# Second layer's edge pipeline: fewer semaphore waits in the aggregation, the time gate and the one-hot masks

A Trainium2 kernel in raw Bass, reviewed for correctness before it was run.

## The reference

~~~python
import numpy as np
import jax
import jax.numpy as jnp
def _softmax(x, axis=-1):
    return jax.nn.softmax(x, axis=axis)
def _gelu(x):
    return jax.nn.gelu(x, approximate=True)
def _silu(x):
    return jax.nn.silu(x)
def _sigmoid(x):
    return jax.nn.sigmoid(x)
def _layernorm(x, axis=-1, eps=1e-05):
    m = jnp.mean(x, axis=axis, keepdims=True)
    v = jnp.var(x, axis=axis, keepdims=True)
    return (x - m) / jnp.sqrt(v + eps)
def _scatter_add(tgt, idx, src, axis=0):
    return tgt.at[idx].add(src)
def _segment_sum(src, seg, n):
    return jax.ops.segment_sum(src, seg, n)
kernel_name = 'mk_gnn_preln_d2_gnn_r8_42a9e3'
def setup_inputs(seed: int=0):
    np.random.seed(seed)
    _w = jnp.asarray
    def _rec_inputs():
        import jax
        import jax.numpy as jnp
        _gk = jax.random.key(seed)
        x = -0.000202 + 1 * jax.random.normal(jax.random.fold_in(_gk, 1), (6250, 128), jnp.float32)
        _s = jax.random.randint(jax.random.fold_in(_gk, 2), (50000,), 0, 6250, jnp.int32)
        _d = jax.random.randint(jax.random.fold_in(_gk, 3), (50000,), 0, 6250, jnp.int32)
        _loop = jnp.arange(6250, dtype=jnp.int32)
        src = jnp.concatenate([_s, _d, _loop])
        dst = jnp.concatenate([_d, _s, _loop])
        _o = jnp.argsort(dst, stable=True)
        src = src[_o]
        dst = dst[_o]
        edge_attr_64 = 0.000102155 + 1.00015 * jax.random.normal(jax.random.fold_in(_gk, 12), (106250, 64), jnp.float32)
        edge_weight = jax.random.uniform(jax.random.fold_in(_gk, 14), (106250,), jnp.float32, 0.0, 0.999999)
        return (x, src, dst, edge_attr_64, edge_weight)
    x, src, dst, edge_attr_64, edge_weight = _rec_inputs()
    def _L0_gnn_setup():
        import jax, jax.numpy as jnp
        import numpy as np
        N, E, F_IN, H, C = (6250, 100000, 128, 4, 32)
        NEG_SLOPE = 0.2
        key = jax.random.key(seed)
        k1, k2, k3, k4, k5, k6, k7 = jax.random.split(key, 7)
        nodes = jax.random.normal(k1, (N, F_IN), dtype=jnp.float32)
        senders = jax.random.randint(k2, (E,), 0, N, dtype=jnp.int32)
        receivers = jax.random.randint(k3, (E,), 0, N, dtype=jnp.int32)
        W = jax.random.normal(k4, (F_IN, H * C), dtype=jnp.float32) / np.sqrt(F_IN)
        b_lin = jnp.zeros((H * C,), dtype=jnp.float32)
        alpha = jax.random.normal(k5, (1, H, 2 * C), dtype=jnp.float32)
        bias = jnp.zeros((H * C,), dtype=jnp.float32)
        return {'nodes': nodes, 'senders': senders, 'receivers': receivers, 'W': W, 'b_lin': b_lin, 'alpha': alpha, 'bias': bias}
    _L0_gnn_all = _L0_gnn_setup()
    _L0_gnn_in = {k: v for k, v in _L0_gnn_all.items() if k in ('W', 'b_lin', 'alpha', 'bias')}
    del _L0_gnn_all
    def _L1_gnn_setup():
        import jax, jax.numpy as jnp
        import numpy as np
        N_NODES = 12500
        N_EDGES = 62500
        IN_CH = 128
        EDGE_CH = 64
        def _glorot(key, shape):
            fan_in, fan_out = (shape[0], shape[1])
            lim = (6.0 / (fan_in + fan_out)) ** 0.5
            return jax.random.uniform(key, shape, jnp.float32, -lim, lim)
        key = jax.random.key(seed)
        ks = jax.random.split(key, 14)
        x = jax.random.normal(ks[0], (N_NODES, IN_CH), jnp.float32)
        edge_index = jax.random.randint(ks[1], (2, N_EDGES), 0, N_NODES, jnp.int64)
        edge_attr = jax.random.normal(ks[2], (N_EDGES, EDGE_CH), jnp.float32)
        timestamps = jax.random.uniform(ks[3], (N_EDGES,), jnp.float32)
        We1 = _glorot(ks[4], (EDGE_CH, 2 * EDGE_CH))
        be1 = jnp.zeros((2 * EDGE_CH,), jnp.float32)
        We2 = _glorot(ks[5], (2 * EDGE_CH, IN_CH))
        be2 = jnp.zeros((IN_CH,), jnp.float32)
        Wt = _glorot(ks[6], (1, IN_CH))
        bt = jnp.zeros((IN_CH,), jnp.float32)
        Wn1 = _glorot(ks[7], (2 * IN_CH, IN_CH))
        bn1 = jnp.zeros((IN_CH,), jnp.float32)
        Wn2 = _glorot(ks[8], (IN_CH, IN_CH))
        bn2 = jnp.zeros((IN_CH,), jnp.float32)
        return {'x': x, 'edge_index': edge_index, 'edge_attr': edge_attr, 'timestamps': timestamps, 'We1': We1, 'be1': be1, 'We2': We2, 'be2': be2, 'Wt': Wt, 'bt': bt, 'Wn1': Wn1, 'bn1': bn1, 'Wn2': Wn2, 'bn2': bn2}
    _L1_gnn_all = _L1_gnn_setup()
    _L1_gnn_in = {k: v for k, v in _L1_gnn_all.items() if k in ('We1', 'be1', 'We2', 'be2', 'Wt', 'bt', 'Wn1', 'bn1', 'Wn2', 'bn2')}
    del _L1_gnn_all
    return {'x': x, 'src': src, 'dst': dst, 'edge_attr_64': edge_attr_64, 'edge_weight': edge_weight, 'L0_gnn_W': _L0_gnn_in['W'], 'L0_gnn_b_lin': _L0_gnn_in['b_lin'], 'L0_gnn_alpha': _L0_gnn_in['alpha'], 'L0_gnn_bias': _L0_gnn_in['bias'], 'L1_gnn_We1': _L1_gnn_in['We1'], 'L1_gnn_be1': _L1_gnn_in['be1'], 'L1_gnn_We2': _L1_gnn_in['We2'], 'L1_gnn_be2': _L1_gnn_in['be2'], 'L1_gnn_Wt': _L1_gnn_in['Wt'], 'L1_gnn_bt': _L1_gnn_in['bt'], 'L1_gnn_Wn1': _L1_gnn_in['Wn1'], 'L1_gnn_bn1': _L1_gnn_in['bn1'], 'L1_gnn_Wn2': _L1_gnn_in['Wn2'], 'L1_gnn_bn2': _L1_gnn_in['bn2']}
def reference(x, src, dst, edge_attr_64, edge_weight, L0_gnn_W, L0_gnn_b_lin, L0_gnn_alpha, L0_gnn_bias, L1_gnn_We1, L1_gnn_be1, L1_gnn_We2, L1_gnn_be2, L1_gnn_Wt, L1_gnn_bt, L1_gnn_Wn1, L1_gnn_bn1, L1_gnn_Wn2, L1_gnn_bn2):
    import jax
    import jax.numpy as jnp
    def _L0_gnn_ref(nodes, senders, receivers, W, b_lin, alpha, bias):
        import jax, jax.numpy as jnp
        import numpy as np
        N, E, F_IN, H, C = (6250, 100000, 128, 4, 32)
        NEG_SLOPE = 0.2
        n = nodes.shape[0]
        x = nodes @ W + b_lin
        loop = jnp.arange(n, dtype=senders.dtype)
        snd = jnp.concatenate([senders, loop])
        rcv = jnp.concatenate([receivers, loop])
        sent = x[snd]
        recvd = x[rcv]
        feat = jnp.concatenate([sent, recvd], axis=1).reshape(-1, H, 2 * C)
        logits = jnp.sum(feat * alpha, axis=-1)
        logits = jax.nn.leaky_relu(logits, negative_slope=NEG_SLOPE)
        seg_max = jax.ops.segment_max(logits, rcv, num_segments=n)
        e = jnp.exp(logits - seg_max[rcv])
        denom = jax.ops.segment_sum(e, rcv, num_segments=n)
        att = e / denom[rcv]
        msgs = att[:, :, None] * sent.reshape(-1, H, C)
        out = jax.ops.segment_sum(msgs, rcv, num_segments=n)
        out = out.reshape(-1, H * C)
        out = out + bias
        return out
    def _L1_gnn_ref(x, edge_index, edge_attr, timestamps, We1, be1, We2, be2, Wt, bt, Wn1, bn1, Wn2, bn2):
        import jax, jax.numpy as jnp
        import numpy as np
        N_NODES = 12500
        N_EDGES = 62500
        IN_CH = 128
        EDGE_CH = 64
        def _glorot(key, shape):
            fan_in, fan_out = (shape[0], shape[1])
            lim = (6.0 / (fan_in + fan_out)) ** 0.5
            return jax.random.uniform(key, shape, jnp.float32, -lim, lim)
        ts = timestamps[:, None]
        ef = jax.nn.relu(edge_attr @ We1 + be1) @ We2 + be2
        tw = jax.nn.sigmoid(ts @ Wt + bt)
        ef = ef * tw
        row, col = (edge_index[0], edge_index[1])
        combined = jnp.concatenate([x[row], ef], axis=1)
        msg = jax.nn.relu(combined @ Wn1 + bn1) @ Wn2 + bn2
        out = jax.ops.segment_sum(msg, col, num_segments=x.shape[0])
        return out + x
    edge_index = jnp.stack([src, dst])
    h = jnp.maximum(_layernorm(x, axis=-1), 0.0)
    x = x + _L0_gnn_ref(h, src, dst, L0_gnn_W, L0_gnn_b_lin, L0_gnn_alpha, L0_gnn_bias)
    h = jnp.maximum(_layernorm(x, axis=-1), 0.0)
    x = x + _L1_gnn_ref(h, edge_index, edge_attr_64, edge_weight, L1_gnn_We1, L1_gnn_be1, L1_gnn_We2, L1_gnn_be2, L1_gnn_Wt, L1_gnn_bt, L1_gnn_Wn1, L1_gnn_bn1, L1_gnn_Wn2, L1_gnn_bn2)
    return x
_drawn_inputs = setup_inputs
def setup_inputs(seed=0):
    import zlib
    import numpy as np
    out = dict(_drawn_inputs(seed))
    spreads = {'L0_gnn_b_lin': (0.0, 0.1),
     'L0_gnn_bias': (0.0, 0.1),
     'L1_gnn_be1': (0.0, 0.32),
     'L1_gnn_be2': (0.0, 0.1),
     'L1_gnn_bt': (0.0, 0.64),
     'L1_gnn_bn1': (0.0, 0.1),
     'L1_gnn_bn2': (0.0, 0.1)}
    factors = {'edge_weight': 8.0, 'L1_gnn_Wt': 6.954}
    for name, (base, spread) in spreads.items():
        noise = np.random.default_rng([zlib.crc32(name.encode()), seed]).standard_normal(out[name].shape)
        drawn = base * np.exp(spread * noise) if base else spread * noise
        out[name] = jnp.asarray(drawn.astype(out[name].dtype))
    for name, factor in factors.items():
        out[name] = (out[name] * factor).astype(out[name].dtype)
    return out
~~~

## The kernel before

This version passed the check below.

Parts that the change does not touch are left out, as marked.

~~~python
from contextlib import ExitStack
import concourse.bass as bass
from concourse import mybir
from concourse.alu_op_type import AluOpType as ALU
P = 128
N = 6250
E = 106250
CH = 128
EC = 64
HEADS = 4
HC = CH // HEADS
SH = 2
NB = (N + P - 1) // P
NPAD = NB * P
UA = 3
UNITS_A = -(-NB // UA)
X_PARTS = [(0, 1), (1, 2), (2, 4), (4, 6), (6, 8), (8, 11), (11, 14), (14, UNITS_A)]
UB = 4
UNITS = -(-NB // UB)
TG = 4
GE = TG * P
RG = 8
HALF = RG // 2
GROUPS = -(-E // (GE * RG)) * RG
TILES = GROUPS * TG
ROUNDS = GROUPS // RG
EPAD = TILES * P
RT = RG * TG
ACCW = (N + P + P - 1) // P * P
BIG = 1.0e38
EPS = 1e-5
LCOL = 5
RW = CH + SH
FW = CH + HEADS
Q4 = P // TG
RING = 3 * RG
SPAN_SIZES = [HALF] + [RG] * (ROUNDS - 1) + [HALF]
SPANS = [(sum(SPAN_SIZES[:r]), z) for r, z in enumerate(SPAN_SIZES)]
TURNS = len(SPANS)
RAW_TURNS = 2
WCOL = 4 * SH * (RT + 2)
CARRY = WCOL + 2 * SH * (RT + 2)
RAW = sum(SPAN_SIZES[:RAW_TURNS]) * TG
WORK = UNITS_A + RAW // UA
ZERO_PARTS = 5
LINE_TILES = []
LINE_STEP = 12
# ... lines 48 to 51 left out
PROJ_SLOTS = 3
LINE_SLOTS = 3
ACT_BATCH = 16
ACT_TURNS = 2
ACT_ROUND = P // ACT_TURNS
ACT_TILES0 = []
SHORT = E // P
EMPTY = range(SHORT, TILES)
BATCH = 16
ENDS = [max(0, N - max(0, E - (g + 1) * GE)) // P if g < GROUPS - 1 else NB for g in range(GROUPS)]
FIRST_END = next(g for g in range(GROUPS) if ENDS[g] > 0)
PARTS = GROUPS - FIRST_END
CUTS = [0] + ENDS[FIRST_END:]
assert all(0 < y - x <= TG for x, y in zip(CUTS, CUTS[1:]))
ROW1, ROW2 = 4 * RW, 4 * CH
SHORT_LINE, ACT_LINE = len(LINE_TILES), len(LINE_TILES) + 1
FETCHED = ACT_LINE + len(ACT_TILES0)
LAST, CLOSE = TURNS - 1, TURNS - 2
STAGES = [0, SPANS[LAST][0] - FIRST_END, PARTS]
assert STAGES == [0, 9, 13] and SPANS[CLOSE][1] == RG
EARLY = range(GROUPS - 6, GROUPS)
PART_SLOTS = 4
GP_MIXES = range(2, STAGES[1])
ACT_BEAT = (6, 5, 5)
ACT_STEP = P // sum(ACT_BEAT) * len(ACT_BEAT)
ACT_TILES = []
# ... lines 78 to 81 left out
def gnn_layers(nc, a, out, table1, table2, table3):
    fp32, i32, u8 = mybir.dt.float32, mybir.dt.int32, mybir.dt.uint8
    ACT = mybir.ActivationFunctionType
    AX = mybir.AxisListType
    ds = bass.ds
    ctx = ExitStack()
    with ctx:
        ctx.enter_context(nc.allow_non_contiguous_dma(reason="columns of 128 numbers"))
        def sb(name, shape, dt=fp32, st=ctx):
            return st.enter_context(nc.sbuf_tensor(name, shape, dt))
# ... lines 92 to 105 left out
        def sem(name):
            return ctx.enter_context(nc.semaphore(name))
        pair = [ctx.enter_context(nc.psum_tensor(f"pair{n}", [P, 2, 512], fp32)) for n in range(2)]
        upper = [ctx.enter_context(nc.psum_tensor(f"bank{n}", [P, 512], fp32)) for n in range(4, 8)]
# ... lines 110 to 124 left out
        eps_col = sb("eps_col", [P, 1])
        dst_rel = sb("dst_rel", [P, TILES])
        dst_first = sb("dst_first", [1, TILES], i32)
        index = sb("index", [P, TILES], i32)
# ... lines 129 to 134 left out
        with ExitStack() as st:
# ... lines 136 to 147 left out
            IN_PAIR = 2 * TILES // P
# ... lines 149 to 243 left out
            def per_head(v, u, n):
                return v[:, blocks_of(u), 0:n].unsqueeze(3).broadcast_to([P, spread_of(u), n, HC])
            def block_rows(b, u):
                return b[:, 0:spread_of(u) * P].rearrange("p (m c) -> p m c", c=CH)
# ... lines 248 to 303 left out
            def rows_of(n, end):
                if n in LINE_TILES or n in ACT_TILES0:
                    return row_of(n).unsqueeze(1)
                return rows0[:, n % (RING * TG):n % (RING * TG) + end - n, :]
            def parts_after(r):
# ... lines 309 to 425 left out
            def first_vector(dve):
# ... lines 427 to 460 left out
                def evacuate(w):
# ... lines 462 to 464 left out
                    dve.wait_ge(projected, w + 1)
                    dve.tensor_tensor(given(w), product(w), bias_ext[:, 0:width(w)].unsqueeze(1).broadcast_to([P, size(w), width(w)]),
                                      ALU.add).then_inc(rows_done, 1)
                    dve.wait_ge(rows_done, w + 1)
# ... lines 469 to 481 left out
                dve.wait_ge(dst_in, 16 * 2)
                dve.tensor_tensor(dst_rel[:, :], dst_int[:, :], first_all[:, :], ALU.subtract).then_inc(rel_done, 1)
                dve.wait_ge(bias_in, 16)
                dve.wait_ge(set_done, 5 + 2 * SH + 3 * len(sizes))
# ... lines 486 to 492 left out
                def penalties(r):
# ... lines 494 to 506 left out
                    note(dve.tensor_scalar(tail_pen[0:n, :], here, line[0:n, P + 1:], -BIG, ALU.not_equal, ALU.mult))
                    note(dve.tensor_tensor(same[:, :], line[0:1, 0:1], line[0:1, 1:2], ALU.is_equal))
                def keep_row_penalties(r):
                    dve.wait_ge(pen_turned, r + 1)
# ... lines 511 to 547 left out
                def mask(n):
                    dve.tensor_scalar(mask_of(n), iota_row[:, :], dst_rel[:, n:n + 1], None, ALU.is_equal).then_inc(early_ready if n // TG in EARLY else oh0, 1)
                def add(n, v):
                    if n:
# ... lines 552 to 554 left out
                def scale_rows(r, g):
                    k = g * TG - SPANS[r][0] * TG
                    for n, end in scale_parts(g):
                        i = k + n - g * TG
                        mine = rows_of(n, end)[:, :, 0:SH * HC].rearrange("p t (h c) -> p t h c", c=HC)
                        dve.tensor_tensor(mine, mine, edge_w[:, r % 2, i:i + end - n, 0:SH].unsqueeze(3).broadcast_to([P, end - n, SH, HC]), ALU.mult).then_inc(scaled_v, 1)
                def open_scaling(r):
                    dve.wait_ge(ew_ready, 2 * (r + 1))
# ... lines 563 to 612 left out
                def shares(i):
# ... lines 614 to 616 left out
                    dve.tensor_tensor(den[:, s, 0:SH], sums_t[:, s, 0:SH], sum_scale[:, s, 0:SH], ALU.mult).then_inc(b_chain, 1)
                    link(dve.tensor_tensor(den[:, s, SH:], sums_t[:, s, SH:SH + 1].broadcast_to([P, m, SH]), sum_scale[:, s, SH:], ALU.mult))
                    linked[0] += 1
                    dve.wait_ge(b_chain, linked[0])
# ... lines 621 to 1031 left out
        with ExitStack() as st:
# ... lines 1033 to 1057 left out
            normed1 = ef[:, :, :].rearrange("p k (m c) -> p k m c", c=CH)
            pre = sb("pre", [P, 2, TG, P], st=st)
            msg = sb("msg", [P, 2, TG, P], st=st)
            b_in, cleared, moments_done, mean1, std_done1, rstd_done, norm1, hrelu1, turned1_s, relu1_s, proj1, rows1 = (
                sem(n) for n in ("b_in", "cleared", "moments_done", "mean1", "std_done1", "rstd_done", "norm1", "hrelu1", "turned1_s", "relu1_s", "proj1", "rows1"))
            tail1_in = sem("tail1_in")
            table1_out = [sem(f"table1_out{q}") for q in range(PROJ_SLOTS)]
            gathered = [sem(f"gathered{k}") for k in range(RG1)]
            w1_in, base1, oh1, h1, r1, h2, gt, efd, z1, radd, r2, agg1, acc1 = (
                sem(n) for n in ("w1_in", "base1", "oh1", "h1", "r1", "h2", "gt", "efd", "z1", "radd", "r2", "agg1", "acc1"))
            ea_in = [sem(f"ea_in{h}") for h in range(2)]
            ts_in = [sem(f"ts_in{h}") for h in range(2)]
            line1_in = [sem(f"line1_in{h}") for h in range(LINE_SLOTS)]
            lines1_in, offsets1_ready, line_added = sem("lines1_in"), sem("offsets1_ready"), sem("line_added")
            f_done, o_done, o_out = sem("f_done"), sem("o_done"), sem("o_out")
            act_in = [sem(f"act_in{h}") for h in range(2)]
            def upto(u):
                return min(u * UB, NB)
            def blocks(u):
                return slice(upto(u), upto(u + 1))
            def each(u):
                return range(upto(u), upto(u + 1))
            def members(u):
                return len(each(u)) if u < UNITS else UB
            def before(u):
                return sum(members(v) for v in range(u))
            def held(u):
                return slice(u * UB, u * UB + members(u))
            def taken1(u):
                return x_rows[:, blocks(u), :] if u < UNITS else rows[:, u - UNITS]
            def normed_of(u):
                return feat[:, blocks(u), 0:CH] if u < UNITS else normed1[:, u % 2]
            def given1(u):
                return proj[:, u % PROJ_SLOTS, 0:members(u), :] if u < UNITS else rows[:, u - UNITS]
            def psum_rows(b, u):
                return b[:, 0:members(u) * P].rearrange("p (m c) -> p m c", c=CH)
            def line_of(g):
                return LINE_TILES1.index(g * TG) if g * TG in LINE_TILES1 else None
            def act_line_of(g):
                return ACT_TILES.index(g * TG) if g * TG in ACT_TILES else None
            def fetched(g):
                return 16 * sum(n not in LINE_TILES1 and n not in ACT_TILES and n not in EMPTY
                                for v in range(g % RG1, g + 1, RG1) for n in range(v * TG, (v + 1) * TG))
            def closed(i):
                return slice(CUTS[i], CUTS[i + 1])
            def edges(g):
                return slice(g % HALF * GE, (g % HALF + 1) * GE)
            def second_sync(sp):
                sp.dma_start(bn1_all[:, :], a["bn1"].partition_broadcast(P)).then_inc(b_in, 16)
                sp.dma_start(wn1a[:, :], a["Wn1"][0:CH, :]).then_inc(b_in, 16)
                sp.dma_start(we1[:, :], a["We1"]).then_inc(w1_in, 16)
                sp.dma_start(we2[:, :], a["We2"]).then_inc(w1_in, 16)
                sp.dma_start(wn1b[:, :], a["Wn1"][CH:, :]).then_inc(w1_in, 16)
                for col, name in ((be1, "be1"), (be2, "be2"), (bt, "bt")):
                    sp.dma_start(col[:, :], a[name].rearrange("(c o) -> c o", o=1)).then_inc(w1_in, 16)
                sp.dma_start(wt[:, :], a["Wt"].rearrange("o c -> c o")).then_inc(w1_in, 16)
                sp.dma_start(offsets1[:, :], a["src_lines1"]).then_inc(lines1_in, 16)
                def load(q):
                    e0 = q * HALF * GE
                    if q >= 2:
                        sp.wait_ge(h1, HALF * (q - 1))
                        sp.wait_ge(gt, HALF * (q - 1))
                    sp.dma_start(ea[:, q % 2, :], a["ea_t"][:, e0:e0 + HALF * GE]).then_inc(ea_in[q % 2], 16)
                    sp.dma_start(ts[:, q % 2, :], a["ts"][e0:e0 + HALF * GE].partition_broadcast(P)).then_inc(ts_in[q % 2], 16)
                def line(j, o):
                    for q, v in enumerate(offsets_of(sp, "line1_", offsets1, j, o, BATCH)):
                        sp.dma_start(octets(rows_y[o + q:o + q + 1, j % LINE_SLOTS, :]), row_at(sp, bytes2, v, ROW2)).then_inc(line1_in[j % LINE_SLOTS], 16)
                def tail():
                    sp.wait_ge(radd, SHORT // TG - RG1 + 1)
                    for o in range(0, E % P, BATCH):
                        fill = min(BATCH, E % P - o)
                        for q, v in enumerate(offsets_of(sp, "line1_", offsets1, SHORT_LINE1, o, fill)):
                            sp.dma_start(octets(rows[o + q:o + q + 1, SHORT // TG % RG1, SHORT % TG, :]), row_at(sp, bytes2, v, ROW2)).then_inc(tail1_in, 16)
                def rows_of(table, u):
                    return table[upto(u) * P:upto(u + 1) * P, :].rearrange("(b p) c -> p b c", p=P)
                load(0)
                load(1)
                for u in range(UNITS):
                    sp.wait_ge(rows1, u + 1)
                    sp.dma_start(rows_of(table2, u), given1(u)).then_inc(table1_out[u % PROJ_SLOTS], 16)
                sp.wait_ge(offsets1_ready, 1)
                for q in range(PROJ_SLOTS):
                    sp.wait_ge(table1_out[q], 16 * len(range(q, UNITS, PROJ_SLOTS)))
                loaded = 2
                for j, n in enumerate(LINE_TILES1):
                    if j >= LINE_SLOTS:
                        sp.wait_ge(radd, LINE_TILES1[j - LINE_SLOTS] // TG + 1)
                    for b, o in enumerate(range(0, P, BATCH)):
                        if loaded * HALF < GROUPS and (loaded - 1) * HALF <= (j * LINE_STEP + b * LINE_STEP * BATCH // P):
                            load(loaded)
                            loaded += 1
                        line(j, o)
                for q in range(loaded, GROUPS // HALF):
                    if q == GROUPS // HALF - 1:
                        tail()
                    load(q)
                for i in range(PARTS):
                    b0, b1 = CUTS[i], CUTS[i + 1]
                    full = min(b1, N // P)
                    sp.wait_ge(o_done, i + 1)
                    sp.dma_start(out[b0 * P:full * P, :].rearrange("(b p) c -> p b c", p=P), x_rows[:, b0:full, :]).then_inc(o_out, 16)
                    if full < b1:
                        sp.dma_start(out[full * P:N, :], x_rows[0:N - full * P, full, :]).then_inc(o_out, 16)
                sp.wait_ge(o_out, 16 * (PARTS + 1))
            def second_gpsimd(gp):
                def gather(g, table):
                    for t in range(TG):
                        n = g * TG + t
                        if n not in LINE_TILES1 and n not in ACT_TILES and n not in EMPTY:
                            gp.indirect_dma_start(rows[:, g % RG1, t, :], None, table,
                                                  bass.IndirectOffsetOnAxis(index[:, n:n + 1], 0)).then_inc(gathered[g % RG1], 16)
                gp.wait_ge(x1_out, 16 * PARTS)
                for g in range(RAW1):
                    gather(g, table3)
                for q in range(PROJ_SLOTS):
                    gp.wait_ge(table1_out[q], 16 * len(range(q, UNITS, PROJ_SLOTS)))
                for g in range(RAW1, GROUPS):
                    if g >= RG1:
                        gp.wait_ge(radd, g - RG1 + 1)
                    gather(g, table2)
            def skewed(parts, after=None):
                for s in range(GROUPS + 3):
                    for lag, part_of in parts:
                        if 0 <= s - lag < GROUPS:
                            part_of(s - lag)
                    if after:
                        after(s)
            def second_tensor(pe):
                def turn(u):
                    pe.wait_ge(hrelu1, before(u + 1))
                    if u >= 2:
                        pe.wait_ge(relu1_s, u - 1)
                    for j in range(members(u)):
                        last = pe.transpose(bank[2 + u % 2][:, j * P:(j + 1) * P], normed_of(u)[:, j, :], ident[:, :])
                    last.then_inc(turned1_s, 1)
                def project(u):
                    pe.wait_ge(relu1_s, u + 1)
                    if u >= 2:
                        pe.wait_ge(rows1, u - 1)
                    for j in range(members(u)):
                        last = pe.matmul(bank[4 + u % 2][:, j * P:(j + 1) * P], turned1[:, u % 2, j * P:(j + 1) * P], wn1a[:, :], start=True, stop=True)
                    last.then_inc(proj1, 1)
                pe.wait_ge(b_in, 16 * 2)
                for u in range(WORK1 + 1):
                    if u < WORK1:
                        turn(u)
                    if u >= 1:
                        project(u - 1)
                pe.wait_ge(w1_in, 16 * 7)
                def first_product(g):
                    if g % HALF == 0:
                        pe.wait_ge(ea_in[g // HALF % 2], 16 * (g // RG + 1))
                    pe.matmul(bank[g % 2][:, :], we1[:, :], ea[:, g // HALF % 2, edges(g)], start=True, stop=True).then_inc(h1, 1)
                def second_product(g):
                    pe.wait_ge(r1, g + 1)
                    pe.matmul(bank[2 + g % 2][:, :], we2[:, :], hidden[:, g % 2], start=True, stop=True).then_inc(h2, 1)
                def third_product(g):
                    pe.wait_ge(efd, g + 1)
                    if g == 0:
                        pe.wait_ge(rows1, WORK1)
                    for t in range(TG):
                        last = pe.matmul(bank[4 + g % 2][:, t * P:(t + 1) * P], ef[:, g % 2, t * P:(t + 1) * P], wn1b[:, :], start=True, stop=True)
                    last.then_inc(z1, 1)
                def aggregate(g):
                    pe.wait_ge(r2, g + 1)
                    pe.wait_ge(oh1, g + 1)
                    if g >= 2:
                        pe.wait_ge(acc1, (g - 1) * TG)
                    if g >= FIRST_END + 2:
                        pe.wait_ge(o_done, g - FIRST_END - 1)
                    for t in range(TG):
                        last = pe.matmul(bank[6 + g % 2][:, t * P:(t + 1) * P], msg[:, g % 2, t, :], onehot[:, g % 2, t, :], start=True, stop=True)
                    last.then_inc(agg1, 1)
                def last_product(s):
                    g = s - 4
                    if g < FIRST_END:
                        return
                    pe.wait_ge(acc1, (g + 1) * TG)
                    for j, b in enumerate(range(CUTS[g - FIRST_END], CUTS[g - FIRST_END + 1])):
                        last = pe.matmul(bank[6 + g % 2][:, j * P:(j + 1) * P], acc[:, b * P:(b + 1) * P], wn2[:, :], start=True, stop=True)
                    last.then_inc(f_done, 1)
                skewed(((0, first_product), (1, second_product), (2, third_product), (3, aggregate)), last_product)
                last_product(GROUPS + 3)
            def second_scalar(act):
                def clear(u):
                    act.wait_ge(s_t, u + 1)
                    act.activation(acc[:, CUTS[u] * P:CUTS[u + 1] * P].rearrange("p (m c) -> p m c", c=P),
                                   iota_row[:, :].unsqueeze(1).broadcast_to([P, spread_of(u), P]), ACT.Copy, scale=0.0).then_inc(cleared, 1)
                def root(u):
                    act.wait_ge(mean1, before(u + 1))
                    act.activation(std1[:, held(u)], mean_var[:, held(u), 1:2].rearrange("p b o -> p (b o)"), ACT.Sqrt,
                                   bias=eps_col[:, 0:1]).then_inc(std_done1, 1)
                def normalize(u):
                    act.wait_ge(norm1, u + 1)
                    if u >= UNITS + 2:
                        act.wait_ge(turned1_s, u - 1)
                    for j in range(members(u)):
                        at = u * UB + j
                        act.activation(normed_of(u)[:, j, :], taken1(u)[:, j, :], ACT.Relu, scale=rstd1[:, at:at + 1],
                                       bias=shift1[:, at:at + 1]).then_inc(hrelu1, 1)
                def keep(u):
                    act.wait_ge(turned1_s, u + 1)
                    if u >= 2:
                        act.wait_ge(proj1, u - 1)
                    m = members(u) * P
                    act.copy(turned1[:, u % 2, 0:m], bank[2 + u % 2][:, 0:m]).then_inc(relu1_s, 1)
                act.activation(std1[:, WORK1 * UB:], eps_col[:, :], ACT.Sqrt).then_inc(cleared, 1)
                for u in range(PARTS):
                    clear(u)
                root(0)
                root(1)
                normalize(0)
                for s in range(1, WORK1 + 1):
                    if s + 1 < WORK1:
                        root(s + 1)
                    if s < WORK1:
                        normalize(s)
                    keep(s - 1)
                act.wait_ge(w1_in, 16 * 7)
                def relu_hidden(g):
                    act.wait_ge(h1, g + 1)
                    act.activation(hidden[:, g % 2], bank[g % 2][:, :], ACT.Relu, bias=be1[:, 0:1]).then_inc(r1, 1)
                def time_gate(g):
                    if g % HALF == 0:
                        act.wait_ge(ts_in[g // HALF % 2], 16 * (g // RG + 1))
                    if g >= 2:
                        act.wait_ge(efd, g - 1)
                    act.activation(gate[:, g % 2], ts[:, g // HALF % 2, edges(g)], ACT.Sigmoid, bias=bt[:, 0:1], scale=wt[:, 0:1]).then_inc(gt, 1)
                def relu_message(g):
                    act.wait_ge(radd, g + 1)
                    act.activation(msg[:, g % 2], pre[:, g % 2], ACT.Relu).then_inc(r2, 1)
                held_offsets = []
                act.wait_ge(offsets1_ready, 1)
                for q in range(PROJ_SLOTS):
                    act.wait_ge(table1_out[q], 16 * len(range(q, UNITS, PROJ_SLOTS)))
                def fetch(s):
                    j, k = divmod(s, ACT_STEP)
                    if j >= len(ACT_TILES):
                        return
                    if k == 0 and j >= 2:
                        act.wait_ge(radd, ACT_TILES[j - 2] // TG + 1)
                    turn, beat = divmod(k, len(ACT_BEAT))
                    o = turn * sum(ACT_BEAT)
                    if beat == 0:
                        held_offsets[:] = offsets_of(act, "line2_", offsets1, ACT_LINE1 + j, o, sum(ACT_BEAT))
                    for q in range(sum(ACT_BEAT[:beat]), sum(ACT_BEAT[:beat + 1])):
                        act.dma_start(octets(rows_z[o + q:o + q + 1, j % 2, :]), row_at(act, bytes2, held_offsets[q], ROW2)).then_inc(act_in[j % 2], 16)
                skewed(((0, relu_hidden), (0, time_gate), (2, relu_message)), fetch)
            def second_vector(dve):
                def statistics(u):
                    if u < UNITS:
                        last_unit = next(i for i in range(PARTS) if CUTS[i + 1] >= upto(u + 1))
                        if last_unit >= GP_MIXES.stop:
                            dve.wait_ge(gp_mixed, len(GP_MIXES))
                        wait_mixed(dve, last_unit)
                    else:
                        dve.wait_ge(gathered[u - UNITS], 16 * TG)
                    for j in range(members(u)):
                        dve.bn_stats(moments[:, u * UB + j, :], taken1(u)[:, j, :]).then_inc(moments_done, 1)
                    for j in range(members(u)):
                        dve.wait_ge(moments_done, before(u) + j + 1)
                        dve.bn_aggr(mean_var[:, u * UB + j, :], moments[:, u * UB + j, :]).then_inc(mean1, 1)
                def scale(u):
                    dve.wait_ge(std_done1, u + 1)
                    dve.reciprocal(rstd1[:, held(u)], std1[:, held(u)]).then_inc(rstd_done, 1)
                    dve.wait_ge(rstd_done, u + 1)
                    dve.scalar_tensor_tensor(shift1[:, held(u)], mean_var[:, held(u), 0:1].rearrange("p b o -> p (b o)"), -1.0, rstd1[:, held(u)],
                                             ALU.mult, ALU.mult).then_inc(norm1, 1)
                def evacuate(u):
                    dve.wait_ge(proj1, u + 1)
                    if PROJ_SLOTS <= u < UNITS:
                        dve.wait_ge(table1_out[u % PROJ_SLOTS], 16 * (u // PROJ_SLOTS))
                    dve.tensor_tensor(given1(u), psum_rows(bank[4 + u % 2], u), bn1_all[:, :].unsqueeze(1).broadcast_to([P, members(u), CH]),
                                      ALU.add).then_inc(rows1, 1)
                dve.wait_ge(lines1_in, 16)
                dve.tensor_scalar(offsets1[:, :], offsets1[:, :], float(ROW2), None, ALU.mult).then_inc(offsets1_ready, 1)
                dve.wait_ge(b_in, 16 * 2)
                for s in range(WORK1 + 4):
                    if s < WORK1:
                        statistics(s)
                    if 1 <= s <= WORK1:
                        scale(s - 1)
                    if s >= 4:
                        evacuate(s - 4)
                dve.wait_ge(x1_out, 16 * PARTS)
                dve.wait_ge(cleared, PARTS + 1)
                at = {0: first_nodes(dve, "first1_", 0)}
                dve.wait_ge(w1_in, 16 * 7)
                def masks(g):
                    dve.tensor_tensor(onehot[:, g % 2], iota_row[:, :].unsqueeze(1).broadcast_to([P, TG, P]),
                                      dst_rel[:, g * TG:(g + 1) * TG].unsqueeze(2).broadcast_to([P, TG, P]), ALU.is_equal).then_inc(oh1, 1)
                def gated(g):
                    dve.wait_ge(h2, g + 1)
                    dve.wait_ge(gt, g + 1)
                    dve.scalar_tensor_tensor(ef[:, g % 2], bank[2 + g % 2][:, :], be2[:, 0:1], gate[:, g % 2], ALU.add, ALU.mult).then_inc(efd, 1)
                def add_sender(g):
                    dve.wait_ge(z1, g + 1)
                    dve.wait_ge(gathered[g % RG1], fetched(g))
                    if g == SHORT // TG:
                        dve.wait_ge(tail1_in, 16 * (E % P))
                    if g < RAW1:
                        dve.wait_ge(rows1, UNITS + g + 1)
                    z = bank[4 + g % 2][:, :].rearrange("p (t c) -> p t c", t=TG)
                    j, i = line_of(g), act_line_of(g)
                    if i is not None:
                        dve.wait_ge(act_in[i % 2], 16 * P * (i // 2 + 1))
                        dve.tensor_tensor(pre[:, g % 2, 0:1], z[:, 0:1], rows_z[:, i % 2:i % 2 + 1, :], ALU.add).then_inc(line_added, 1)
                        dve.wait_ge(line_added, sum(LINE_TILES1[q] < g * TG for q in range(len(LINE_TILES1))) + i + 1)
                        dve.tensor_tensor(pre[:, g % 2, 1:TG], z[:, 1:TG], rows[:, g % RG1, 1:TG], ALU.add).then_inc(radd, 1)
                    elif j is None:
                        dve.tensor_tensor(pre[:, g % 2], z, rows[:, g % RG1], ALU.add).then_inc(radd, 1)
                    else:
                        dve.wait_ge(line1_in[j % LINE_SLOTS], 16 * P * (j // LINE_SLOTS + 1))
                        dve.tensor_tensor(pre[:, g % 2, 0:1], z[:, 0:1], rows_y[:, j % LINE_SLOTS:j % LINE_SLOTS + 1, :], ALU.add).then_inc(line_added, 1)
                        dve.wait_ge(line_added, j + sum(n < g * TG for n in ACT_TILES) + 1)
                        dve.tensor_tensor(pre[:, g % 2, 1:TG], z[:, 1:TG], rows[:, g % RG1, 1:TG], ALU.add).then_inc(radd, 1)
                def add(g):
                    if g % HALF == 1 and g + HALF - 1 < GROUPS:
                        at[g + HALF - 1] = first_nodes(dve, "first1_", g + HALF - 1)
                    dve.wait_ge(agg1, g + 1)
                    for t in range(TG):
                        v = at[g - g % HALF][g % HALF * TG + t]
                        if g or t:
                            dve.wait_ge(acc1, g * TG + t)
                        dve.tensor_tensor(acc[:, ds(v, P)], acc[:, ds(v, P)], bank[6 + g % 2][:, t * P:(t + 1) * P], ALU.add).then_inc(acc1, 1)
                def base(s):
                    b, k = divmod(s, HALF)
                    if b < NB and k == 0:
                        dve.tensor_tensor(x_rows[:, b, :], x_rows[:, b, :], feat[:, b, 0:CH], ALU.add).then_inc(base1, 1)
                    if b < NB and k == 2:
                        dve.wait_ge(base1, 2 * b + 1)
                        dve.scalar_tensor_tensor(x_rows[:, b, :], bn2_all[:, :], count[:, b:b + 1], x_rows[:, b, :], ALU.mult, ALU.add).then_inc(base1, 1)
                def output(s):
                    base(s)
                    g = s - 4
                    if g < FIRST_END:
                        return
                    if g == FIRST_END:
                        dve.wait_ge(base1, 2 * NB)
                    i = g - FIRST_END
                    m = CUTS[i + 1] - CUTS[i]
                    dve.wait_ge(f_done, i + 1)
                    dve.tensor_tensor(x_rows[:, closed(i), :], bank[6 + g % 2][:, 0:m * P].rearrange("p (m c) -> p m c", m=m), x_rows[:, closed(i), :],
                                      ALU.add).then_inc(o_done, 1)
                skewed(((2, masks), (1, gated), (2, add_sender), (3, add)), output)
                output(GROUPS + 3)
        with nc.Block() as block:
            @block.gpsimd
            def _(gp):
                first_gpsimd(gp)
                second_gpsimd(gp)
            @block.scalar
            def _(act):
                first_scalar(act)
                second_scalar(act)
            @block.sync
            def _(sp):
                first_sync(sp)
                second_sync(sp)
            @block.tensor
            def _(pe):
                first_tensor(pe)
                second_tensor(pe)
            @block.vector
            def _(dve):
                first_vector(dve)
                second_vector(dve)
def kernel(**inputs):
    import numpy as np
    import concourse.bacc as bacc
    from concourse.bass_utils import run_bass_kernel_spmd
    def arr(name):
        return np.ascontiguousarray(np.asarray(inputs[name]))
    def padded(v, shape, fill=0):
        full = np.full(shape, fill, v.dtype)
        full[tuple(slice(0, s) for s in v.shape)] = v
        return full
    src = padded(arr("src"), (EPAD,))
    dst = padded(arr("dst"), (EPAD,), N)
    line = np.full((EPAD + 2,), -1, dst.dtype)
    line[1:EPAD + 1] = dst
    halo = np.stack([line[n * P:n * P + P + 2] for n in range(TILES)])
    halo = np.concatenate([padded(halo[g * TG:(g + z) * TG], (z * TG + 2, P + 2)) for g, z in SPANS for _ in range(SH)])
    feed = {
        "x": padded(arr("x"), (NPAD, CH)),
        "src_tile": np.ascontiguousarray(src.reshape(TILES, P).T),
        "dst_tile": np.ascontiguousarray(dst.reshape(TILES, P).T),
        "src_lines": np.ascontiguousarray(src.reshape(TILES, P)[LINE_TILES + [SHORT] + ACT_TILES0]),
        "src_lines1": np.ascontiguousarray(src.reshape(TILES, P)[LINE_TILES1 + [SHORT] + ACT_TILES]),
        "dst_first": np.ascontiguousarray(dst.reshape(TILES, P)[:, 0]).reshape(1, TILES),
        "dst_halo": np.ascontiguousarray(halo),
        "ea_t": np.ascontiguousarray(padded(arr("edge_attr_64"), (EPAD, EC)).T),
        "ts": padded(arr("edge_weight"), (EPAD,)),
        "W": arr("L0_gnn_W"), "b_lin": arr("L0_gnn_b_lin"), "alpha": arr("L0_gnn_alpha"), "bias": arr("L0_gnn_bias"),
        "We1": arr("L1_gnn_We1"), "be1": arr("L1_gnn_be1"), "We2": arr("L1_gnn_We2"), "be2": arr("L1_gnn_be2"),
        "Wt": arr("L1_gnn_Wt"), "bt": arr("L1_gnn_bt"), "Wn1": arr("L1_gnn_Wn1"), "bn1": arr("L1_gnn_bn1"),
        "Wn2": arr("L1_gnn_Wn2"), "bn2": arr("L1_gnn_bn2"),
    }
    nc = bacc.Bacc("TRN2", target_bir_lowering=False, num_devices=1)
    arrays, aps = {}, {}
    for name, v in feed.items():
        arrays[f"in_{name}"] = v
        aps[name] = nc.dram_tensor(f"in_{name}", v.shape, mybir.dt.from_np(v.dtype), kind="ExternalInput").ap()
    fp32 = mybir.dt.float32
    out = nc.dram_tensor("out_0", (N, CH), fp32, kind="ExternalOutput").ap()
    table1 = nc.dram_tensor("table1", (NPAD, RW), fp32, kind="Internal").ap()
    table2 = nc.dram_tensor("table2", (NPAD, CH), fp32, kind="Internal").ap()
    table3 = nc.dram_tensor("table3", (NPAD, CH), fp32, kind="Internal").ap()
    gnn_layers(nc, aps, out, table1, table2, table3)
    return run_bass_kernel_spmd(nc, [arrays], core_ids=[0]).results[0]["out_0"]
~~~

## The change

The change trims synchronisation from the second layer's steady-state loop over 208 edge groups. The aggregation matmul relies on its `r2` wait to cover the one-hot masks and the freeing of its PSUM bank. The time gate relies on the loop's skew for the release of its two-slot buffer. With no reader left, `masks` drops its increment of `oh1`, so the Tensor, Scalar and Vector queues carry fewer semaphore operations per group.

~~~diff
--- before.py
+++ after.py
@@ -1219,11 +1219,8 @@
                         last = pe.matmul(bank[4 + g % 2][:, t * P:(t + 1) * P], ef[:, g % 2, t * P:(t + 1) * P], wn1b[:, :], start=True, stop=True)
                     last.then_inc(z1, 1)
                 def aggregate(g):
                     pe.wait_ge(r2, g + 1)
-                    pe.wait_ge(oh1, g + 1)
-                    if g >= 2:
-                        pe.wait_ge(acc1, (g - 1) * TG)
                     if g >= FIRST_END + 2:
                         pe.wait_ge(o_done, g - FIRST_END - 1)
                     for t in range(TG):
                         last = pe.matmul(bank[6 + g % 2][:, t * P:(t + 1) * P], msg[:, g % 2, t, :], onehot[:, g % 2, t, :], start=True, stop=True)
@@ -1279,10 +1276,8 @@
                     act.activation(hidden[:, g % 2], bank[g % 2][:, :], ACT.Relu, bias=be1[:, 0:1]).then_inc(r1, 1)
                 def time_gate(g):
                     if g % HALF == 0:
                         act.wait_ge(ts_in[g // HALF % 2], 16 * (g // RG + 1))
-                    if g >= 2:
-                        act.wait_ge(efd, g - 1)
                     act.activation(gate[:, g % 2], ts[:, g // HALF % 2, edges(g)], ACT.Sigmoid, bias=bt[:, 0:1], scale=wt[:, 0:1]).then_inc(gt, 1)
                 def relu_message(g):
                     act.wait_ge(radd, g + 1)
                     act.activation(msg[:, g % 2], pre[:, g % 2], ACT.Relu).then_inc(r2, 1)
@@ -1344,9 +1339,9 @@
                 at = {0: first_nodes(dve, "first1_", 0)}
                 dve.wait_ge(w1_in, 16 * 7)
                 def masks(g):
                     dve.tensor_tensor(onehot[:, g % 2], iota_row[:, :].unsqueeze(1).broadcast_to([P, TG, P]),
-                                      dst_rel[:, g * TG:(g + 1) * TG].unsqueeze(2).broadcast_to([P, TG, P]), ALU.is_equal).then_inc(oh1, 1)
+                                      dst_rel[:, g * TG:(g + 1) * TG].unsqueeze(2).broadcast_to([P, TG, P]), ALU.is_equal)
                 def gated(g):
                     dve.wait_ge(h2, g + 1)
                     dve.wait_ge(gt, g + 1)
                     dve.scalar_tensor_tensor(ef[:, g % 2], bank[2 + g % 2][:, :], be2[:, 0:1], gate[:, g % 2], ALU.add, ALU.mult).then_inc(efd, 1)
~~~

## The check

The check is the build for the chip, then a run in the instruction-level simulator with its race detector on. The run must end, and the outputs must be finite and agree with the reference within bounds. The ways it can end:

A. it passes
B. a data race: two accesses to the same memory (SBUF, PSUM or DRAM) that nothing orders, a PSUM bank conflict among them
C. a semaphore race: a wait that different increments can meet, or an increment or clear that is not ordered with a wait and can change what the wait sees
D. deadlock or hang: instructions wait on each other for ever, whether the build finds the cycle, the simulator stops, or the run times out
E. NaN or inf turns up in an output or on the way
F. wrong values: finite, but they differ from the reference by more than the check allows
G. a read of memory that was never written or still holds another tile's data, or an access out of bounds
H. the build refuses the kernel: no space, an operand or instruction that the hardware rules do not allow, or a check of the builder such as low-precision accumulation
I. the chip stops the program with an error

## The review, before the run

Three waits are gone, so each needs a replacement chain through the waits that remain. The Vector order at step s is `masks(s-2)`, `gated(s-1)`, `add_sender(s-2)`, `add(s-3)`. The Scalar order is `relu_hidden(s)`, `time_gate(s)`, `relu_message(s-2)`, `fetch(s)`. The Tensor order is `first_product(s)`, `second_product(s-1)`, `third_product(s-2)`, `aggregate(s-3)`.

**One-hot read (`oh1`).** `masks(g)` is issued before `add_sender(g)` in the same Vector step. The chain is `radd` → `relu_message(g)` → `r2` → `aggregate(g)`. It holds if a later Vector completion implies the earlier ones. The Trainium skill's PSUM page calls the Vector queue strict FIFO. For a group in `LINE_TILES1` or `ACT_TILES` the old code does not lean on this, though: there `add_sender` waits on `line_added` between two disjoint writes of `pre`. This is a moderate doubt.

**One-hot reuse.** `add(g-2)` waits `agg1 >= g-1` at Vector step g+1, and `masks(g)` comes at step g+2. Safe.

**PSUM bank `6 + g % 2` (`acc1`).** `aggregate(g)` needs `r2 >= g+1`, hence `add_sender(g)` at Vector step g+2. The reader `add(g-2)` is at step g+1, so it is earlier in the same queue. This holds under the same in-order assumption. `last_product` keeps its own `acc1` wait, and the `o_done` wait still protects its bank.

**Gate buffer (`efd`).** `time_gate(g)` writes `gate[:, g % 2]`, which `gated(g-2)` reads.
- In steady state, `relu_message(g-3)` at Scalar step g-1 waits `radd >= g-2`.
- `add_sender(g-3)` and `gated(g-2)` share Vector step g-1, and `gated` goes first. For g >= 3 the order is inherited.
- For g = 2 the required message would be `relu_message(-1)`, which `skewed` never calls. `relu_message(0)` runs after `time_gate(2)`.

What the Scalar queue has waited for before `time_gate(2)` is the setup, `ts_in` and `h1 >= 3`. `first_product(2)` raises `h1` to 3. The Tensor queue has by then passed `second_product(0)`, which waits only `r1 >= 1`. The first Tensor wait on `efd` is in `third_product(0)`, at step 2 but after `first_product(2)`. `fetch` never waits on `radd` here: `ACT_TILES` is empty, so it returns first.

So nothing orders the read of `gate[:, 0]` by `gated(0)` before its overwrite by `time_gate(2)`. `gated(0)` waits `h2 >= 1` and `gt >= 1`, which are lower bounds and do not hold the Scalar engine back. The removed line gave exactly `efd >= 1` here. If the Vector engine is late, for example on `first_nodes`, group 0 takes group 2's gate. Even with lucky timing the pair is unordered.

**Other buffers.**
- `hidden` and banks 0–1: `first_product(g)` follows `second_product(g-2)`, which waited on `r1`. Safe.
- `ef` and banks 2–5: `add_sender(g-2)` waits on `z1` before `gated(g)`. Safe.
- `pre` and `msg`: the `agg1` wait in `add` covers both. Safe.
- `ts` and `ea`: `load` still waits on `h1` and `gt`. Safe.

**Counts.** `oh1` has neither increments nor waits left. `efd`, `acc1` and `gt` keep one writer each. Removing waits cannot create a cycle. Shapes, dtypes and arithmetic are unchanged.

The least trusted place is `time_gate(2)`, before the `radd` chain has started.

A 12%, B 82%, C 1%, D 1%, E 0.5%, F 2%, G 0.5%, H 0.5%, I 0.5%.

Forecast: B

## The result

The version failed with a data race.

~~~text
RaceCondition: Single-core race (core 0)
WRITE(gate) without proper synchronization with prior op READ(gate) which is DVE instruction #3220, but this WRITE is only synchronized with DVE instructions through #3216.
Prior Instruction I-23358 : DVE TensorScalarPtr wait:S[gt]>=1 out=[dt.float32@ef_set:[[1024, 128], [1, 512]]] in=[dt.float32@pair1_set:[[1024, 128], [1, 512]], dt.float32@be2_set:[[1, 128], [1, 1]], dt.float32@gate_set:[[1024, 128], [1, 512]]] op0=AluOpType.add reverse0=False op1=AluOpType.mult reverse1=False apply_transpose=False is_tensor_scalar_addr=False is_scalar_tensor_tensor=True is_tensor_tensor_scan=False negate_second_output=False  update:S[efd]++1
Current Instruction I-6589 : ACT Activation out=[dt.float32@gate_set:[[1024, 128], [1, 512]]] in=[dt.float32@ts_set+1024:[[4096, 128], [1, 512]], dt.float32@bt_set:[[1, 128], [1, 1]], dt.float32@wt_set:[[1, 128], [1, 1]], 0] func=ActivationFunctionType.Sigmoid  update:S[gt]++1
~~~

## The repair

A later version passed the same check. Against the failing version:

~~~diff
--- before.py
+++ after.py
@@ -1271,18 +1271,20 @@
                         normalize(s)
                     keep(s - 1)
                 act.wait_ge(w1_in, 16 * 7)
                 def relu_hidden(g):
                     act.wait_ge(h1, g + 1)
                     act.activation(hidden[:, g % 2], bank[g % 2][:, :], ACT.Relu, bias=be1[:, 0:1]).then_inc(r1, 1)
                 def time_gate(g):
                     if g % HALF == 0:
                         act.wait_ge(ts_in[g // HALF % 2], 16 * (g // RG + 1))
+                    if g == 2:
+                        act.wait_ge(efd, 1)
                     act.activation(gate[:, g % 2], ts[:, g // HALF % 2, edges(g)], ACT.Sigmoid, bias=bt[:, 0:1], scale=wt[:, 0:1]).then_inc(gt, 1)
                 def relu_message(g):
                     act.wait_ge(radd, g + 1)
                     act.activation(msg[:, g % 2], pre[:, g % 2], ACT.Relu).then_inc(r2, 1)
                 held_offsets = []
                 act.wait_ge(offsets1_ready, 1)
                 for q in range(PROJ_SLOTS):
                     act.wait_ge(table1_out[q], 16 * len(range(q, UNITS, PROJ_SLOTS)))
                 def fetch(s):
~~~

## Why

**The fault.** `gate` has two slots, picked by `g % 2`. The Scalar engine writes a slot in `time_gate(g)`, and the Vector engine reads it in `gated(g)`. A write for group g must therefore come after the read for group g-2. The change removed the line that said so: `if g >= 2:` with `act.wait_ge(efd, g - 1)`.

**From the message to the trips.** The prior instruction waits `S[gt]>=1`. `gated` waits `gt` at `g + 1`, so this is `gated(0)`. It reads `gate_set` with no offset, which is slot 0.

The current instruction reads `ts_set+1024`. GE is 4 × 128 = 512, so 1024 is 2 × GE. A row of 4096 holds two halves of 2048, so this is position 2 in the first half. That fits g = 2, 10, 18 and so on. The conflicting read is that of group 0, and from g = 3 on another chain orders the writes, so the write is `time_gate(2)`.

**Why nothing orders them.** At Scalar step 2 the order is `relu_hidden(2)`, `time_gate(2)`, then `relu_message(0)`.
- `relu_hidden(2)` waits `h1 >= 3`. That shows that `first_product(2)` has finished.
- Ahead of `first_product(2)` the Tensor queue has passed `second_product(0)`, which waits on `r1`. Its first wait on `efd` is in `third_product(0)`, which comes after `first_product(2)` in the same step.
- `relu_message(0)` is the Scalar engine's first wait on `radd` in this loop, and it comes just after the write.

Nothing there tells the Scalar engine that `gated(0)` has read its slot. `gated(0)` itself waits `h2` and `gt` as lower bounds, so it does not hold the writer back.

**Why only this trip.** For g >= 3, `relu_message(g-3)` comes before `time_gate(g)` in the Scalar queue and waits `radd >= g-2`. `add_sender(g-3)` gives that increment in Vector step g-1, after `gated(g-2)` of the same step. For g = 2 the chain would need `relu_message(-1)`, which `skewed` never calls. Trips 0 and 1 have no earlier reader in this loop.

**The repair.** `if g == 2:` with `act.wait_ge(efd, 1)` puts back exactly the missing edge. `efd` reaches 1 when `gated(0)` completes, so the read is over before the write starts. This is a real ordering and does not merely silence the check. It cannot close a cycle: `gated(0)` needs `time_gate(0)`, `relu_hidden(0)` and `second_product(0)`, all queued earlier on their engines.

**What has nothing to do with it.** The repaired version passed without the `oh1` wait and increment, without the `acc1` wait in `aggregate`, and without the general `efd` wait. Those removals are covered by the remaining chain through `radd` and `r2`, as far as this check goes.

**Not settled.** The message says the write is synchronised through DVE instruction #3216 and the read is #3220. Parts of the code are left out, so #3216 is not matched to a line here. The run stopped at the race, so it does not show whether any output value was wrong.

## On a chip

It could do harm: if the Scalar engine runs ahead, group 0's edge features are multiplied by group 2's time gate, which gives finite wrong values with no error. This rests on the code and on the Trainium skill's page "Trainium Architecture — The Big Picture", by which engines run independently and unsynchronised access to the same memory is a real hazard. Nothing shown tells whether the timing on a chip would reach it.

## The review in hindsight

The review was right in letter, buffer and trip. The deciding step was to test the inherited chain at its first index: "For g = 2 the required message would be `relu_message(-1)`, which `skewed` never calls." It then closed the other routes to the Scalar engine, `h1`, `ts_in` and `fetch`, one by one. Its claim that g >= 3 is ordered agrees with the repair, which guards g = 2 alone.

Its "moderate doubt" about in-order Vector completion behind `oh1` and `acc1` was answered, as far as this check goes, by the repaired version, which passed without them.

One reason is weak. For "`ef` and banks 2–5" it quotes only the `z1` wait in `add_sender(g-2)`. That orders the reuse of `ef`, but it does not protect the banks. Banks 2–3 are safe because `third_product(g-2)` waits on `efd` ahead of `second_product(g)` in the Tensor queue. Banks 4–5 are safe because `aggregate(g-2)` waits on `r2` ahead of `third_product(g)`. The verdict "Safe" stood, but for lines it did not name.

## What to carry to other kernels

When a wait is removed because a skewed pipeline already implies it, write the implying chain with its index and put in the first trip that needs it. If the chain asks for a stage at a negative index, the chain does not order that trip, even where it orders every later one, and another ordering must be found or added. A consumer's lower-bound wait on the producer does not keep the producer from overwriting a two-slot buffer; where the two are compute engines, the producer needs its own evidence that the read is over. Here one guarded wait, on the one uncovered trip, passed the check; in another kernel, count how many trips the chain leaves uncovered.
